# Graph transformer layer: edge aggregation, linear attention and a gated expert FFN

A Trainium2 kernel in raw Bass, and a series of changes to it. Each change is traced through the code, then its result is given.

The kernel walks the row tiles of `x` twice, with one instruction queue per engine and semaphores as the only order between them. The first walk (`walk1`) normalises each tile, builds the k features in `phi1` for the key-value sums, and interleaves the edge stages, in which pool gathers rows and scatter-adds messages into the DRAM tensor `agg`. The second walk (`walk2`) runs a software pipeline in which step t prepares tile t + 1, mixes tile t in `bank(4)` and `bank(5)`, and gates and feeds forward earlier tiles through `bank(6)` and `bank(7)`. In the second walk most matmul operands are split into high and low parts: act copies the high part out of PSUM and dve subtracts it to get the low part. Counts are written as `count_of(tile, per, k)`, that is tile index times increments per tile plus k, so every producer must raise its semaphore a fixed number of times per tile.

## The inputs

The reference program's inputs, by name, type and shape:

~~~text
x: float32 [10000, 1024]
src: int32 [2500]
dst: int32 [2500]
L0_gnn_W: float32 [1024, 1024]
L0_gnn_b: float32 [1024]
L0_mix_Wq: float32 [16, 64, 64]
L0_mix_Wk: float32 [16, 64, 64]
L0_mix_Wv: float32 [16, 64, 64]
L0_mix_Wo: float32 [1024, 1024]
L0_ffn_w_in: float32 [64, 1024]
L0_ffn_w_out: float32 [1024, 32]
L0_ffn_w1: float32 [64, 1024]
L0_ffn_w2: float32 [8, 1024, 32]
L0_ffn_wg: float32 [2, 1024]
L0_ffn_we: float32 [8, 1024]
L0_ffn_gb: float32 [2]
L0_ffn_eb: float32 [8]
~~~

## The kernel

This version passes the check below. Parts that the changes do not touch are left out, as marked.

~~~python
from contextlib import ExitStack
import concourse.bass as bass
from concourse import mybir
ALU = mybir.AluOpType
ACT = mybir.ActivationFunctionType
AX_X = mybir.AxisListType.X
F32 = mybir.dt.float32
F32R = mybir.dt.float32r
F16 = mybir.dt.float16
I32 = mybir.dt.int32
U32 = mybir.dt.uint32
P = 128
RING = 3
HALF = 512
LN_EPS = 1e-5
Z_EPS = 1e-6
Y_SCALE_MAX = 32.0
A_SCALE_MAX = float(2 ** 14)
W_TOP = float(2 ** 15)
BIG = 1e30
class Tile:
    def __init__(self, base, i=None):
# ... lines 23 to 26 left out
    def __add__(self, d):
        return Tile(self.base + d, self.i)
    def __sub__(self, d):
        return Tile(self.base - d, self.i)
    def within(self, count):
        return self.i is not None or 0 <= self.base < count
def count_of(tile, per, k):
    return tile.n * per + k
def carry(eng, cell):
    return eng.tensor_tensor(cell[0:1, 1:2], cell[0:1, 0:1], cell[0:1, 0:1], ALU.add)
def wait(eng, sem, value):
    if not isinstance(value, int) or value > 0:
        eng.wait_ge(sem, value)
def gps_layer(nc, x, src, dst, gnn_W, gnn_b, Wq, Wk, Wv, Wo, w_in, w_out, w1, w2, wg, we, gb, eb, out):
    N, D = x.shape
    E = src.shape[0]
    H, DH = Wq.shape[0], Wq.shape[1]
    HID = w_out.shape[1]
    NEXP = w2.shape[0]
    NGRP = wg.shape[0]
    EPG = NEXP // NGRP
    C = D // P
    CH = C // 2
    NTF, REM = N // P, N % P
    NT = NTF + 1
    EP = 125
    ET = E // EP
    FIN = 4 * HID + NGRP + NEXP
    assert D == 1024 and DH == 64 and H * DH == D and REM and E == EP * ET and EPG * NGRP == NEXP
    assert NGRP == 2 and HID == 32 and NEXP == 8
    G_ROWS = (NT + 1) * P
    PAD_SRC = N
# ... lines 59 to 62 left out
    P2_TURNS = (NTF - 2 - P2_FIRST) // RING
    agg = nc.dram_tensor("agg_rows", (G_ROWS, D), F32, kind="Internal").ap()
    dis_rows = nc.dram_tensor("deg_inv_sqrt", (NT, P), F32, kind="Internal").ap()
    ZF = (NT + 1)
    ZPARTS = 8
    zcuts = [ZF * k // ZPARTS for k in range(ZPARTS + 1)]
    with ExitStack() as ctx:
        def sb(name, shape, dt=F32):
            return ctx.enter_context(nc.sbuf_tensor(name, shape, dt))
        def sem(name):
            return ctx.enter_context(nc.semaphore(name))
# ... lines 74 to 90 left out
        XNW = C * (P + 1)
# ... lines 92 to 127 left out
        kvn = xn[:, :].rearrange("p (c n) -> p c n", c=C)
        kvnT = xn2[:, :].rearrange("p (c n) -> p c n", c=C)
        kvT = phi[:, :].rearrange("p (c n) -> p c n", c=C)
        pool_cell = sb("pool_cell", [1, 2])
        dve_cell = sb("dve_cell", [1, 2])
        ident = sb("ident", [P, P])
        ones = sb("ones", [P, P])
        below = sb("below", [P, P])
# ... lines 136 to 180 left out
        NSIL = 2 * HID
# ... lines 182 to 189 left out
        ps = ctx.enter_context(nc.psum_tensor("ps", [P, 8, HALF], F32))
        def bank(b):
            return ps[:, b, :]
# ... lines 193 to 219 left out
        x1T_ready = sem("x1T_ready")
        k_done = sem("k_done")
        kexp_done = sem("kexp_done")
        k_neg, q_neg = sem("k_neg"), sem("q_neg")
        phik_ready = sem("phik_ready")
        kv_done = sem("kv_done")
        e_cols = sem("e_cols")
        e_chain = sem("e_chain")
        e_gathered = sem("e_gathered")
        e_rstd = sem("e_rstd")
        e_summed = sem("e_summed")
        e_out = sem("e_out")
        e_carried = sem("e_carried")
        mid_dve = sem("mid_dve")
        mid_pe = sem("mid_pe")
        mid_act = sem("mid_act")
# ... lines 236 to 249 left out
        h_turned, h_hi, h_lo = sem("h_turned"), sem("h_hi"), sem("h_lo")
        q_done = sem("q_done")
        qexp_done = sem("qexp_done")
        phiq_ready = sem("phiq_ready")
        phik_scaled = sem("phik_scaled")
        z_chain = sem("z_chain")
        mix_done = sem("mix_done")
# ... lines 257 to 266 left out
        def rows_of(t):
            if t.i is None and t.base == NTF:
                return slice(NTF * P, N), REM
            return (bass.ds(t.n * P, P) if t.i is not None else slice(t.base * P, (t.base + 1) * P)), P
        def walk1(eng, step, edge):
            for t in range(P1_FIRST):
                step(Tile(t))
# ... lines 274 to 286 left out
            for t in range(first + RING * ET, NT):
                step(Tile(t))
        def walk2(eng, step):
            for t in range(-1, P2_FIRST):
                step(Tile(t))
            with eng.Fori(0, P2_TURNS) as i:
                for u in range(RING):
                    step(Tile(P2_FIRST + u, i))
            for t in range(P2_FIRST + RING * P2_TURNS, NT + 2):
                step(Tile(t))
        JOBS = ([("w", c, h) for c in range(C) for h in range(2)] + [("fin", c, 0) for c in range(C)]
                + [("wo", 0, h) for h in range(2)] + [("w2", g, h) for g in range(NGRP) for h in range(2)])
        NCONST = 10
        BD = 6
        PREP_HOT, PREP_DEG, PREP_DIST, PREP_MAX, PREP_POW, PREP_SCALE, PREP_OHN = 8, 9, 10, 11, 16, 17, 20
        MID_KVN, MID_MAX, MID_ROW, MID_SCALE, MID_ALL = 13, 23, 30, 31, 40
        GATE_EXP, GATE_N = 9, 27
        @block.sync
        def _(sp):
            sp.wait_ge(consts, NCONST)
            sp.dma_start(src_i[0:EP, :], src.rearrange("(p t) -> p t", t=ET)).then_inc(idx_loaded, 16)
            sp.dma_start(dst_i[0:EP, :], dst.rearrange("(p t) -> p t", t=ET)).then_inc(idx_loaded, 16)
            sp.dma_start(srcb[:, 0:EP, :], src.rearrange("(p t) -> p t", t=ET).partition_broadcast(P))\
              .then_inc(srcb_loaded, 16)
            sp.dma_start(wrows, gnn_W.rearrange("(o p) i -> p o i", p=P)).then_inc(w_loaded, 16)
            for w, t in ((Wq, wqbd), (Wk, wkbd), (Wv, wvbd[:, :, :])):
                two = w.rearrange("(c i) d e -> i d c e", i=2)
                for k in range(2):
                    sp.dma_start(t[k * DH:(k + 1) * DH, :, k * DH:(k + 1) * DH], two[k]).then_inc(bd_loaded, 16)
            def load1(t):
                r, n = rows_of(t)
                sp.dma_start(xin[t.slot][0:n, :], x[r, :]).then_inc(x1_loaded[t.slot], 16)
            for t in range(RING):
                load1(Tile(t))
            sp.dma_start(wcat1[0:2 * HID, :], w_in).then_inc(ffn_loaded, 16)
            sp.dma_start(wcat1[2 * HID:4 * HID, :], w1).then_inc(ffn_loaded, 16)
            sp.dma_start(wcat2[0:NGRP, :], wg).then_inc(ffn_loaded, 16)
            sp.dma_start(wcat2[NGRP:, :], we).then_inc(ffn_loaded, 16)
            for k in range(3):
                sp.dma_start(wout3[:, :, k * HID:(k + 1) * HID],
# ... lines 327 to 335 left out
            def step(t):
                if (t + RING).within(NT):
                    sp.wait_ge(xn1_ready, count_of(t, 1, 1))
                    load1(t + RING)
            def edge(i, part):
                pass
# ... lines 342 to 348 left out
            sp.wait_ge(xn1_ready, NT)
            sp.wait_ge(agg_zeroed, 16 * ZPARTS)
            sp.wait_ge(agg_added, 16 * ET)
            load2(Tile(0))
            def step(t):
                if (t + 2).within(NT):
                    wait(sp, xp_ready, count_of(t - 1, 2, 2))
                    wait(sp, y_turned, count_of(t - 1, 2, 2))
                    if t.base == 0:
                        sp.wait_ge(mid_pe, 5)
                    load2(t + 2)
                if (t - 2).within(NT):
                    sp.wait_ge(out_ready, count_of(t - 2, 2, 2))
                    r, n = rows_of(t - 2)
                    sp.dma_start(out[r, :], xp[(t - 2).slot][0:n, :]).then_inc(stored[(t - 2).slot], 16)
            walk2(sp, step)
            for s in range(RING):
                sp.wait_ge(stored[s], 16 * len(range(s, NT, RING)))
        @block.gpsimd
        def _(pool):
            pool.memset(src_i[:, :], PAD_SRC).then_inc(consts, 1)
            pool.memset(dst_i[:, :], 0).then_inc(consts, 1)
            pool.memset(srcb, PAD_SRC).then_inc(consts, 1)
            pool.memset(wqbd, 0.0).then_inc(consts, 1)
            pool.memset(wkbd, 0.0).then_inc(consts, 1)
            pool.memset(wvbd[:, :, :], 0.0).then_inc(consts, 1)
            pool.memset(ident[:, :], 0.0).then_inc(consts, 1)
            pool.memset(below[:, :], 1.0).then_inc(consts, 1)
            pool.memset(tri[:, :, :], 1.0).then_inc(consts, 1)
            pool.memset(pool_cell[:, :], 0.0).then_inc(consts, 1)
            pool.wait_ge(consts, NCONST)
            pool.affine_select(out=ident[:, :], in_=ident[:, :], compare_op=ALU.not_equal, fill=1.0, base=0,
                               pattern=[[-1, P]], channel_multiplier=1).then_inc(prep_pool, 1)
            pool.iota(iota_i[:, :], pattern=[[1, P]], base=0, channel_multiplier=0).then_inc(prep_pool, 1)
            pool.iota(dump_i[:, :], pattern=[[0, 1]], base=NT * P, channel_multiplier=1).then_inc(prep_pool, 1)
            pool.affine_select(out=below[:, :], in_=below[:, :], compare_op=ALU.is_gt, fill=0.0, base=0,
                               pattern=[[-1, P]], channel_multiplier=1).then_inc(prep_pool, 1)
# ... lines 386 to 399 left out
            def rstd1(t):
                pool.wait_ge(var1_ready, count_of(t, 1, 1))
                m = mv[t.slot]
                pool.tensor_tensor(m[:, 1:2], m[:, 1:2], mhalf[:, 0:1], ALU.pow).then_inc(rstd1_ready, 1)
                pool.wait_ge(rstd1_ready, count_of(t, 1, 1))
                pool.tensor_copy(mvt[:, bass.ds(t.n, 1), :], m[:, None, :]).then_inc(mv_kept, 1)
            rstd1(Tile(0))
            rstd1(Tile(1))
            pool.wait_ge(job_done, len(JOBS))
            def step(t):
                if (t + 2).within(NT):
                    rstd1(t + 2)
            def edge(i, part):
                if part == 0:
                    pool.wait_ge(e_cols, i * 3 + 1)
                    wait(pool, e_summed, i * 2)
                    wait(pool, e_carried, i * 2)
                    carry(pool, pool_cell).then_inc(e_carried, 1)
                    pool.indirect_dma_start(
                        out=xe[:, :], out_offset=None, in_=x,
                        in_offset=bass.IndirectOffsetOnAxis(ap=e_dst[:, :].bitcast(U32), axis=0),
                    ).then_inc(e_gathered, 16)
                if part == 1:
                    pool.wait_ge(e_chain, i * 11 + 9)
                    pool.tensor_tensor(e_mv[:, 1:2], e_mv[:, 1:2], mhalf[:, 0:1], ALU.pow).then_inc(e_rstd, 1)
                if part == RING:
                    pool.wait_ge(e_out, i * 2 + 2)
                    pool.wait_ge(e_chain, i * 11 + 6)
                    wait(pool, agg_added, i * 16)
                    pool.wait_ge(agg_zeroed, 16 * ZPARTS)
                    pool.wait_ge(e_carried, i * 2 + 1)
                    carry(pool, pool_cell).then_inc(e_carried, 1)
                    pool.indirect_dma_start(
                        out=agg, out_offset=bass.IndirectOffsetOnAxis(ap=e_idx[:, :].bitcast(U32), axis=0),
                        in_=msum[:, :], in_offset=None, compute_op=ALU.add,
                    ).then_inc(agg_added, 16)
            walk1(pool, step, edge)
            def step(t):
                if (t - 1).within(NT):
                    pool.wait_ge(ln2_chain, count_of(t - 1, 3, 3))
                    pool.tensor_tensor(mv2[:, 1:2], mv2[:, 1:2], mhalf[:, 0:1], ALU.pow).then_inc(rstd2_ready, 1)
                if (t + 1).within(NT):
                    n = t + 1
                    if t.base == -1:
                        pool.wait_ge(mid_act, 6)
                    for h in range(2):
                        pool.wait_ge(phiq_ready, count_of(n, 2, h + 1))
                        e = phi[:, h * HALF:(h + 1) * HALF]
                        pool.tensor_tensor(e, e, ksb[:, h * HALF:(h + 1) * HALF], ALU.mult)\
                            .then_inc(phik_scaled, 1)
                    pool.wait_ge(z_chain, count_of(n, 3, 3))
                    p3 = phi[:, :].rearrange("p (h d) -> p h d", d=DH)
                    pool.tensor_tensor(p3, p3, z16[:, :, None].to_broadcast([P, H, DH]), ALU.mult)\
                        .then_inc(a_ready, 1)
            walk2(pool, step)
        @block.scalar
        def _(act):
            act.wait_ge(consts_dve, 1)
            for k in range(ZPARTS):
                a, b = zcuts[k], zcuts[k + 1]
                act.dma_start(agg[a * P:b * P, :].rearrange("(p a) d -> p a d", p=P),
                              zeros[:, None, :].to_broadcast([P, b - a, D])).then_inc(agg_zeroed, 16)
            act.wait_ge(prep_dve, PREP_SCALE)
            for j, (kind, c, h) in enumerate(JOBS):
                act.wait_ge(job_done, j + 1)
# ... lines 465 to 471 left out
                else:
                    o = act.activation(w2_hi[:, c, h * HALF:(h + 1) * HALF], b, ACT.Copy)
                o.then_inc(job_hi, 1)
            def negative_exp(o, i, negated, done, count):
                act.activation(o, i, ACT.Relu, scale=-1.0).then_inc(negated, 1)
                act.wait_ge(negated, count)
                act.activation(o, o, ACT.Exp, scale=-1.0).then_inc(done, 1)
            def turn(t):
                for h in range(2):
                    act.wait_ge(x1_turned, count_of(t, 2, h + 1))
                    wait(act, k_done, count_of(t - 1, 2, h + 1))
                    act.activation(x1T[:, h * CH:(h + 1) * CH, :].rearrange("p c n -> p (c n)"), bank(h),
                                   ACT.Copy).then_inc(x1T_ready, 1)
            turn(Tile(0))
            def step(t):
                for h in range(2):
                    act.wait_ge(k_done, count_of(t, 2, h + 1))
                    wait(act, phik_ready, count_of(t - 1, 2, h + 1))
                    negative_exp(ex1[:, h * HALF:(h + 1) * HALF], bank(2 + h), k_neg, kexp_done, count_of(t, 2, h + 1))
                if (t + 1).within(NT):
                    turn(t + 1)
            def edge(i, part):
                if part == 2:
                    wait(act, agg_added, i * 16)
                    for h in range(2):
                        act.wait_ge(e_summed, i * 2 + 1 + h)
                        act.activation(msum[:, h * HALF:(h + 1) * HALF], bank(7), ACT.Copy).then_inc(e_out, 1)
            walk1(act, step, edge)
            act.wait_ge(mid_pe, 1)
            act.wait_ge(agg_added, 16 * ET)
            for h in range(2):
                act.activation(kvnT[:, h * CH:(h + 1) * CH, :].rearrange("p c n -> p (c n)"), bank(h),
                               ACT.Copy).then_inc(mid_act, 1)
            act.wait_ge(mid_pe, 2)
            for h in range(2):
                act.activation(kvT[:, h * CH:(h + 1) * CH, :].rearrange("p c n -> p (c n)"), bank(2 + h),
                               ACT.Copy).then_inc(mid_act, 1)
            act.wait_ge(mid_pe, 5)
            for h in range(2):
                act.activation(ksb[:, h * HALF:(h + 1) * HALF], bank(h), ACT.Copy).then_inc(mid_act, 1)
            act.wait_ge(mid_dve, MID_SCALE)
            for j in range(2 * C):
                act.wait_ge(m_done, j + 1)
                act.activation(m_hi[:, j // 2, (j % 2) * HALF:(j % 2 + 1) * HALF], bank(4 + j % 4), ACT.Copy,
                               scale=s_m).then_inc(m_hi_done, 1)
            def normalise(t):
                act.wait_ge(x2_loaded[t.slot], t.turn * 16 + 16)
                wait(act, x_turned, count_of(t - 1, 2, 2))
                wait(act, y_ready, count_of(t - 1, 1, 1))
                act.activation(xn[:, :], xin[t.slot][:, :], ACT.Identity, bias=nb[:, bass.ds(t.n, 1)],
                               scale=mvt[:, bass.ds(t.n, 1), 1:2].rearrange("p a b -> p (a b)"))\
                   .then_inc(xn_ready, 1)
            def high(t, turned, done, dest, scale=1.0):
                for h in range(2):
                    act.wait_ge(turned, count_of(t, 2, h + 1))
                    act.activation(dest[:, h * CH:(h + 1) * CH, :].rearrange("p c n -> p (c n)"), bank(h),
                                   ACT.Copy, scale=scale).then_inc(done, 1)
            act.wait_ge(mid_pe, 3)
            act.wait_ge(mid_dve, MID_ALL)
            normalise(Tile(0))
            def step(t):
                if (t + 1).within(NT):
                    n = t + 1
                    wait(act, fin_done, count_of(t - 2, 1, 1))
                    high(n, x_turned, x_hi, fT_hi)
                    wait(act, a_turned, count_of(t, 2, 2))
                    for h in range(2):
                        act.wait_ge(q_done, count_of(n, 2, h + 1))
                        negative_exp(phi[:, h * HALF:(h + 1) * HALF], bank(2 + h), q_neg, qexp_done,
                                     count_of(n, 2, h + 1))
                if (t - 1).within(NT):
                    if not (t + 1).within(NT):
                        act.wait_ge(q_done, 2 * NT)
                    else:
                        act.wait_ge(q_done, count_of(t + 1, 2, 2))
                    high(t - 1, n_turned, n_hi, fT_hi)
                if (t + 1).within(NT):
                    n = t + 1
                    wait(act, mix_done, count_of(t - 2, 2, 2))
                    high(n, y_turned, y_hi, yT_hi[n.slot], s_y)
                if (t - 1).within(NT):
                    p = t - 1
                    act.wait_ge(gate_chain, count_of(p, GATE_N, GATE_EXP))
                    act.activation(exb[:, :], exb[:, :], ACT.Exp).then_inc(gate_exp, 1)
                    act.wait_ge(h_turned, count_of(p, 1, 1))
                    wait(act, ffn_done, count_of(t - 2, 2, 2))
                    act.activation(hwT_hi[:, :, :].rearrange("p c n -> p (c n)"), ps[:, 7, 0:2 * P], ACT.Copy)\
                       .then_inc(h_hi, 1)
                    act.activation(sh3T[:, :], ps[0:3 * HID, 7, 2 * P:3 * P], ACT.Copy).then_inc(h_hi, 1)
                if (t + 1).within(NT):
                    high(t + 1, a_turned, a_hi, aT_hi[(t + 1).slot], s_a)
                if (t + 2).within(NT):
                    normalise(t + 2)
            walk2(act, step)
        @block.tensor
        def _(pe):
            def wide(b, per, c):
                return bank(b)[:, c * per:(c + 1) * per]
            pe.wait_ge(consts_dve, 3)
            pe.wait_ge(prep_pool, 1)
            pe.wait_ge(prep_dve, PREP_HOT)
# ... lines 573 to 575 left out
            pe.wait_ge(prep_pool, 7)
            pe.matmul(bank(2)[0:NT, 0:P], dis[:, :], ident[:, :], start=True, stop=True).then_inc(prep_pe, 1)
            pe.wait_ge(prep_dve, PREP_MAX)
            pe.matmul(bank(3)[0:1, 0:P], mx[:, 0:1], ident[:, :], start=True, stop=True).then_inc(prep_pe, 1)
            pe.wait_ge(prep_dve, PREP_POW)
            pe.matmul(bank(3)[:, 0:1], ones[0:1, :], row[0:1, 0:1], start=True, stop=True).then_inc(prep_pe, 1)
            pe.wait_ge(w_loaded, 16)
            for j, (kind, c, h) in enumerate(JOBS):
                if j >= 2:
# ... lines 585 to 612 left out
            def turn(t):
                pe.wait_ge(xn1_ready, count_of(t, 1, 1))
                for h in range(2):
                    wait(pe, x1T_ready, count_of(t - 1, 2, h + 1))
                    for c in range(CH):
                        mm = pe.transpose(wide(h, P, c), xn1[t.slot][:, h * CH + c, 0:P], ident[:, :])
                    mm.then_inc(x1_turned, 1)
# ... lines 620 to 630 left out
            def step(t):
                for h in range(2):
                    pe.wait_ge(x1T_ready, count_of(t, 2, h + 1))
                    wait(pe, phik_ready, count_of(t - 1, 2, h + 1))
                    for c in range(CH):
                        mm = pe.matmul(wide(2 + h, P, c), x1T[:, h * CH + c, :], wkbd[:, h * CH + c, :],
                                       start=True, stop=True)
                    mm.then_inc(k_done, 1)
                if (t + 1).within(NT):
                    turn(t + 1)
                if (t - 1).within(NT):
                    keyval(t - 1, P)
            def edge(i, part):
                if part == 2:
                    pe.wait_ge(e_chain, i * 11 + 11)
                    for h in range(2):
                        wait(pe, e_out, i * 2 + h)
                        pe.matmul(bank(7), same[:, :], xe[:, h * HALF:(h + 1) * HALF], start=True, stop=True)\
                          .then_inc(e_summed, 1)
# ... lines 650 to 677 left out
            def turn2(t, ready, what, turned, free, free_at):
                pe.wait_ge(ready, count_of(t, 1, 1))
                for h in range(2):
                    if free is not None:
                        wait(pe, free, free_at(h))
                    for c in range(CH):
                        mm = pe.transpose(wide(h, P, c), what[:, (h * CH + c) * P:(h * CH + c + 1) * P],
                                          ident[:, :])
                    mm.then_inc(turned, 1)
            def mix(t, part):
                h, quarter = part // 4, part % 4
                if quarter == 0:
                    wait(pe, mix_read, count_of(t - 1, 2, h + 1))
                    pe.wait_ge(y_lo, count_of(t, 2, 2))
                    if t.base == 0 and h == 0:
                        pe.wait_ge(m_lo_done, 2 * C)
                if quarter == 2:
                    pe.wait_ge(a_lo, count_of(t, 2, 2))
                s = t.slot
                hi, lo, u_hi, u_lo = ((yT_hi[s], yT_lo[s], w_hi, w_lo) if quarter < 2
                                      else (aT_hi[s], aT_lo[s], m_hi, m_lo))
                cols = slice(h * HALF, (h + 1) * HALF)
                for c in range((quarter % 2) * CH, (quarter % 2 + 1) * CH):
                    pe.matmul(bank(4 + h), hi[:, c, :], u_hi[:, c, cols], start=(quarter == 0 and c == 0),
                              stop=False)
                    pe.matmul(bank(4 + h), hi[:, c, :], u_lo[:, c, cols], start=False, stop=False)
                    mm = pe.matmul(bank(4 + h), lo[:, c, :], u_hi[:, c, cols], start=False,
                                   stop=(quarter == 3 and c == C - 1))
                if quarter == 3:
                    mm.then_inc(mix_done, 1)
            def thrice(o, l_hi, l_lo, r_hi, r_lo, start, stop):
                pe.matmul(o, l_hi, r_hi, start=start, stop=False)
                pe.matmul(o, l_hi, r_lo, start=False, stop=False)
                return pe.matmul(o, l_lo, r_hi, start=False, stop=stop)
            def step(t):
                now, prep, post = t.within(NT), (t + 1).within(NT), (t - 1).within(NT)
                n, p = t + 1, t - 1
                if now:
                    mix(t, 0)
                if prep:
                    if t.base == -1:
                        pe.wait_ge(mid_act, 6)
                    turn2(n, xn_ready, xn, x_turned, a_lo, lambda h: count_of(t, 2, h + 1))
                if now:
                    mix(t, 1)
                if prep:
                    for h in range(2):
                        pe.wait_ge(x_lo, count_of(n, 2, h + 1))
                        wait(pe, phiq_ready, count_of(t, 2, h + 1))
                        for c in range(CH):
                            cc = h * CH + c
# ... lines 729 to 738 left out
                if post:
                    pe.wait_ge(n_lo, count_of(p, 2, 2))
                    wait(pe, out_ready, count_of(t - 2, 2, 1))
                    for c in range(C):
                        mm = thrice(bank(6)[:, 0:FIN], fT_hi[:, c, :], fT_lo[:, c, :], fin_hi[:, c, :],
# ... lines 744 to 749 left out
                if now:
                    mix(t, 4)
                    mix(t, 5)
                if post:
                    pe.wait_ge(gate_chain, count_of(p, GATE_N, GATE_N))
                    wait(pe, out_ready, count_of(t - 2, 2, 2))
                    for g in range(NGRP):
                        pe.transpose(ps[:, 7, g * P:(g + 1) * P],
                                     hw[:, g * EPG:(g + 1) * EPG, :].rearrange("p e h -> p (e h)"), ident[:, :])
                    pe.matmul(ps[0:3 * HID, 7, 2 * P:3 * P], sh3[:, :].bitcast(F32), ident[:, :],
                              start=True, stop=True).then_inc(h_turned, 1)
                if now:
                    mix(t, 6)
                if prep:
                    turn2(n, a_ready, phi, a_turned, y_lo, lambda h: count_of(n, 2, h + 1))
                if now:
                    mix(t, 7)
                if post:
                    pe.wait_ge(h_hi, count_of(p, 2, 2))
                    pe.wait_ge(h_lo, count_of(p, 1, 1))
                    for h in range(2):
                        cols = slice(h * HALF, (h + 1) * HALF)
                        for g in range(NGRP):
                            thrice(bank(6 + h), hwT_hi[:, g, :], hwT_lo[:, g, :], w2_hi[:, g, cols],
                                   w2_lo[:, g, cols], g == 0, False)
                        pe.matmul(bank(6 + h), sh3T[:, :], wo3[:, cols], start=False, stop=True)\
                          .then_inc(ffn_done, 1)
            walk2(pe, step)
        @block.vector
        def _(dve):
            def chain(s, start=0):
                state = [start]
                def do(inst):
                    inst.then_inc(s, 1)
                    state[0] = state[0] + 1
                    dve.wait_ge(s, state[0])
                return do, state
            dve.memset(zeros, 0.0).then_inc(consts_dve, 1)
            dve.memset(bdmask[:, :], 0.0).then_inc(consts_dve, 1)
            dve.memset(ones[:, :], 1.0).then_inc(consts_dve, 1)
            dve.wait_ge(consts_dve, 2)
            for k in range(2):
                dve.memset(bdmask[k * DH:(k + 1) * DH, k * DH:(k + 1) * DH], 1.0).then_inc(consts_dve, 1)
            dve.memset(pen_a[:, 0:EPG], -BIG).then_inc(consts_dve, 1)
            dve.memset(pen_a[:, EPG:], BIG).then_inc(consts_dve, 1)
            dve.memset(pen_b[:, 0:EPG], 0.0).then_inc(consts_dve, 1)
            dve.memset(pen_b[:, EPG:], -BIG).then_inc(consts_dve, 1)
            dve.memset(row[:, :], 0.0).then_inc(consts_dve, 1)
            dve.memset(dve_cell[:, :], 0.0).then_inc(consts_dve, 1)
            do, at = chain(prep_dve)
            dve.wait_ge(consts_dve, 11)
            dve.wait_ge(prep_pool, 6)
            dve.wait_ge(idx_loaded, 32)
            do(dve.tensor_copy(src_f[:, :], src_i[:, :]))
# ... lines 804 to 819 left out
            def max_abs(o, i):
                return dve.tensor_reduce(o, i, AX_X, ALU.max, apply_absolute_value=True)
            def power_of_two(do, v, factor, top):
# ... lines 823 to 825 left out
                do(dve.tensor_scalar(v.bitcast(I32), v.bitcast(I32), 0x7F800000, None, ALU.bitwise_and))
            dve.wait_ge(w_loaded, 16)
            do(max_abs(mx[:, 0:1], wrows.rearrange("p o i -> p (o i)")))
            assert at[0] == PREP_MAX
# ... lines 830 to 852 left out
            dve.wait_ge(wq_split, 1)
            dve.tensor_tensor(wq_lo[:, :, :], wqbd, wq_hi[:, :, :].bitcast(F32), ALU.subtract).then_inc(wq_split, 1)
            dve.wait_ge(dis_gathered, 16 * 2 * ET)
            do(dve.tensor_tensor(norm[:, :], dis_src[:, :], dis_dst[:, :], ALU.mult))
# ... lines 857 to 863 left out
            def statistics(t):
                dve.wait_ge(x1_loaded[t.slot], t.turn * 16 + 16)
                wait(dve, mv_kept, count_of(t - RING, 1, 1))
                for h in range(2):
                    o = dve.bn_stats(stats[:, h, :], xin[t.slot][:, h * HALF:(h + 1) * HALF])
                m = mv[t.slot]
                o.then_inc(stats1_done, 1)
                dve.wait_ge(stats1_done, count_of(t, 2, 1))
                carry(dve, dve_cell)
                dve.bn_aggr(m[:, :], stats[:, :, :]).then_inc(stats1_done, 1)
                dve.wait_ge(stats1_done, count_of(t, 2, 2))
                dve.tensor_scalar(m[:, 1:2], m[:, 1:2], LN_EPS, None, ALU.add).then_inc(var1_ready, 1)
            def normal(t):
                dve.wait_ge(rstd1_ready, count_of(t, 1, 1))
                wait(dve, kv_done, count_of(t - RING, 1, 1))
                m = mv[t.slot]
                dve.tensor_scalar(xn1[t.slot][:, :, 0:P], xin[t.slot][:, :].rearrange("p (c f) -> p c f", c=C),
                                  m[:, 0:1], m[:, 1:2], ALU.subtract, ALU.mult).then_inc(xn1_ready, 1)
            statistics(Tile(0))
            statistics(Tile(1))
            normal(Tile(0))
            def step(t):
                if (t + 2).within(NT):
                    statistics(t + 2)
                if (t + 1).within(NT):
                    normal(t + 1)
                for h in range(2):
                    cols = slice(h * HALF, (h + 1) * HALF)
                    dve.wait_ge(kexp_done, count_of(t, 2, h + 1))
                    dve.scalar_tensor_tensor(phi1[t.slot][:, cols], bank(2 + h), 0.0, ex1[:, cols], ALU.max, ALU.add)\
                       .then_inc(phik_ready, 1)
            def edge(i, part):
                def col(k):
                    return e_sc[:, k:k + 1]
                src_c, norm_c, dup_c, gap_c, rn_c = [col(k) for k in range(5)]
                if part == 0:
                    one = bass.ds(i, 1)
                    dve.tensor_copy(e_dst[:, :], dst_i[:, one]).then_inc(e_cols, 1)
                    dve.tensor_copy(src_c, src_f[:, one]).then_inc(e_cols, 1)
                    dve.tensor_copy(norm_c, norm[:, one]).then_inc(e_cols, 1)
                    dve.wait_ge(e_cols, i * 3 + 3)
                    wait(dve, e_summed, i * 2)
                    do, _ = chain(e_chain, i * 11)
                    do(dve.tensor_scalar(same[:, :], srcb[:, :, one].rearrange("p e o -> p (e o)"), src_c, None,
                                         ALU.is_equal))
                    do(dve.tensor_tensor(same_t[:, :], same[:, :], below[:, :], ALU.mult))
                    do(dve.tensor_reduce(dup_c, same_t[:, :], AX_X, ALU.add))
                    do(dve.tensor_scalar(dup_c, dup_c, 1.0, None, ALU.min))
                    do(dve.tensor_scalar(gap_c, dump_f[:, :], src_c, None, ALU.subtract))
                    wait(dve, agg_added, i * 16)
                    do(dve.tensor_scalar(e_idx[:, :], dup_c, gap_c, src_c, ALU.mult, ALU.add))
                if part == 1:
                    dve.wait_ge(e_gathered, i * 16 + 16)
                    do, _ = chain(e_chain, i * 11 + 6)
                    dve.bn_stats(e_stats[:, 0, :], xe[:, 0:HALF])
                    do(dve.bn_stats(e_stats[:, 1, :], xe[:, HALF:D]))
                    carry(dve, dve_cell)
                    do(dve.bn_aggr(e_mv[:, :], e_stats[:, :, :]))
                    do(dve.tensor_scalar(e_mv[:, 1:2], e_mv[:, 1:2], LN_EPS, None, ALU.add))
                if part == 2:
                    dve.wait_ge(e_rstd, i + 1)
                    do, _ = chain(e_chain, i * 11 + 9)
                    do(dve.tensor_tensor(rn_c, e_mv[:, 1:2], norm_c, ALU.mult))
                    do(dve.tensor_scalar(xe[:, :], xe[:, :], e_mv[:, 0:1], rn_c, ALU.subtract, ALU.mult))
# ... lines 928 to 973 left out
            def low(t, hi_done, done, hi, lo, scale=None):
                for h in range(2):
                    dve.wait_ge(hi_done, count_of(t, 2, h + 1))
                    o = lo[:, h * CH:(h + 1) * CH, :].rearrange("p c n -> p (c n)")
                    g = hi[:, h * CH:(h + 1) * CH, :].rearrange("p c n -> p (c n)")
                    if scale is None:
                        i = dve.tensor_tensor(o, bank(h), g.bitcast(F32), ALU.subtract)
                    else:
                        i = dve.scalar_tensor_tensor(o, bank(h), scale, g, ALU.mult, ALU.subtract)
                    i.then_inc(done, 1)
            def mixed(t, h):
                cols = slice(h * HALF, (h + 1) * HALF)
                x_ = xp[t.slot][:, cols]
                dve.wait_ge(mix_done, count_of(t, 2, h + 1))
                if t.i is not None or t.turn >= 1:
                    dve.wait_ge(stored[t.slot], t.turn * 16)
                dve.scalar_tensor_tensor(x_, bank(4 + h), t_inv, xin[t.slot][:, cols], ALU.mult, ALU.add)\
                   .then_inc(mix_read, 1)
                dve.wait_ge(mix_read, count_of(t, 2, h + 1))
                dve.scalar_tensor_tensor(x_, bias_b[:, cols], rowsum[:, bass.ds(t.n, 1)], x_, ALU.mult, ALU.add)\
                   .then_inc(xp_ready, 1)
                dve.wait_ge(xp_ready, count_of(t, 2, h + 1))
                return dve.bn_stats(stats2[:, h, :], x_)
            def gate_in(p):
                do, at = chain(gate_chain, count_of(p, GATE_N, 0))
                f = bank(6)
                dve.wait_ge(fin_done, count_of(p, 1, 1))
                do(dve.tensor_tensor(lg[:, :], f[:, 4 * HID:FIN], gbias[:, :], ALU.add))
                do(dve.tensor_scalar(gs[:, 0:1], lg[:, 1:2], lg[:, 0:1], None, ALU.subtract))
                do(dve.tensor_scalar(gs[:, 1:2], gs[:, 0:1], 0.0, None, ALU.is_gt))
                do(dve.scalar_tensor_tensor(exb[:, 0:1], gs[:, 0:1], -1.0, gs[:, 0:1], ALU.mult, ALU.min))
                do(dve.scalar_tensor_tensor(v8[:, :], pen_a[:, :], gs[:, 1:2], pen_b[:, :], ALU.mult, ALU.add))
                do(dve.tensor_tensor(v8[:, :], v8[:, :], lg[:, NGRP:], ALU.add))
                do(dve.tensor_reduce(gs[:, 2:3], v8[:, :], AX_X, ALU.max))
                do(dve.tensor_scalar(exb[:, 1 + NSIL:], v8[:, :], gs[:, 2:3], None, ALU.subtract))
                do(dve.tensor_scalar(exb[:, 1:1 + NSIL].rearrange("p (k h) -> p k h", k=2),
                                     f[:, 0:4 * HID].rearrange("p (k h) -> p k h", k=2)[:, :, 0:HID],
                                     -1.0, 80.0, ALU.mult, ALU.min))
            def gate_out(p):
# ... lines 1013 to 1032 left out
                do(dve.tensor_scalar(rank[:, :], rank[:, :], gs[:, 5:6], None, ALU.mult))
                wait(dve, h_turned, count_of(p - 1, 1, 1))
                do(dve.tensor_tensor(hw[:, :, :], hs[:, None, HID:].to_broadcast([P, NEXP, HID]),
                                     rank[:, :, None].to_broadcast([P, NEXP, HID]), ALU.mult))
# ... lines 1037 to 1039 left out
            def step(t):
                now, prep, post = t.within(NT), (t + 1).within(NT), (t - 1).within(NT)
                n, p = t + 1, t - 1
                if (t - 2).within(NT):
                    for h in range(2):
                        o = xp[(t - 2).slot][:, h * HALF:(h + 1) * HALF]
                        dve.wait_ge(ffn_done, count_of(t - 2, 2, h + 1))
                        dve.tensor_tensor(o, bank(6 + h), o, ALU.add).then_inc(out_ready, 1)
                if post:
                    mixed(p, 1).then_inc(ln2_chain, 1)
                    dve.wait_ge(ln2_chain, count_of(p, 3, 1))
                    carry(dve, dve_cell)
                    dve.bn_aggr(mv2[:, :], stats2[:, :, :]).then_inc(ln2_chain, 1)
                    dve.wait_ge(ln2_chain, count_of(p, 3, 2))
                    dve.tensor_scalar(mv2[:, 1:2], mv2[:, 1:2], LN_EPS, None, ALU.add).then_inc(ln2_chain, 1)
                if prep:
                    low(n, x_hi, x_lo, fT_hi, fT_lo)
                if post:
                    dve.wait_ge(rstd2_ready, count_of(p, 1, 1))
                    wait(dve, n_turned, count_of(t - 2, 2, 2))
                    dve.tensor_scalar(xn2[:, :], xp[p.slot][:, :], mv2[:, 0:1], mv2[:, 1:2], ALU.subtract,
                                      ALU.mult).then_inc(xn2_ready, 1)
                if prep:
                    dve.wait_ge(g_loaded[n.slot], n.turn * 16 + 16)
                    dve.scalar_tensor_tensor(gin[n.slot], xn[:, :], dis2[:, bass.ds(n.n, 1)], gin[n.slot],
                                             ALU.mult, ALU.add).then_inc(y_ready, 1)
                if post:
                    low(p, n_hi, n_lo, fT_hi, fT_lo)
                if prep:
                    for h in range(2):
                        cols = slice(h * HALF, (h + 1) * HALF)
                        dve.wait_ge(qexp_done, count_of(n, 2, h + 1))
                        dve.scalar_tensor_tensor(phi[:, cols], bank(2 + h), 0.0, phi[:, cols], ALU.max, ALU.add)\
                           .then_inc(phiq_ready, 1)
                    low(n, y_hi, y_lo, yT_hi[n.slot], yT_lo[n.slot], s_y)
                if post:
                    gate_in(p)
                if prep:
                    dve.wait_ge(phik_scaled, count_of(n, 2, 2))
                    dve.tensor_reduce(z16[:, :], phi[:, :].rearrange("p (h d) -> p h d", d=DH), AX_X, ALU.add)\
                       .then_inc(z_chain, 1)
                    dve.wait_ge(z_chain, count_of(n, 3, 1))
                    dve.tensor_scalar(z16[:, :], z16[:, :], Z_EPS, None, ALU.add).then_inc(z_chain, 1)
                    dve.wait_ge(z_chain, count_of(n, 3, 2))
                    dve.reciprocal(z16[:, :], z16[:, :]).then_inc(z_chain, 1)
                if post:
                    gate_out(p)
                if now:
                    mixed(t, 0)
                if post:
                    dve.wait_ge(h_hi, count_of(p, 2, 2))
                    dve.tensor_tensor(hwT_lo[:, :, :].rearrange("p c n -> p (c n)"), ps[:, 7, 0:2 * P],
                                      hwT_hi[:, :, :].rearrange("p c n -> p (c n)").bitcast(F32), ALU.subtract)\
                       .then_inc(h_lo, 1)
                if prep:
                    low(n, a_hi, a_lo, aT_hi[n.slot], aT_lo[n.slot], s_a)
            walk2(dve, step)
_INS = ['x', 'src', 'dst', 'L0_gnn_W', 'L0_gnn_b', 'L0_mix_Wq', 'L0_mix_Wk', 'L0_mix_Wv', 'L0_mix_Wo',
        'L0_ffn_w_in', 'L0_ffn_w_out', 'L0_ffn_w1', 'L0_ffn_w2', 'L0_ffn_wg', 'L0_ffn_we', 'L0_ffn_gb', 'L0_ffn_eb']
def kernel(**inputs):
# ... lines 1100 to 1105 left out
    for name in _INS:
        a = _np.ascontiguousarray(inputs[name])
        arrays[f"in_{name}_dram"] = a
        args.append(nc.dram_tensor(f"in_{name}_dram", a.shape, _mybir.dt.from_np(a.dtype), kind="ExternalInput").ap())
    shape = inputs["x"].shape
    args.append(nc.dram_tensor("out_0_dram", shape, _mybir.dt.float32, kind="ExternalOutput").ap())
# ... lines 1112 to 1115 left out
~~~

## The check

Each version is built for the chip and then run in the instruction-level simulator with its race detector on. The run must end, and the outputs must be finite and agree with the reference within bounds. A version can fail by a data race (a PSUM bank conflict among them), a semaphore race, a deadlock, NaN or inf, wrong values, a read of memory that it has not written, or a refusal by the build. The simulator fills memory that was never written with NaN and refuses most reads of bytes that still belong to an earlier tile.

## Change 1, to the kernel above

~~~diff
--- before.py
+++ after.py
@@ -487,7 +487,7 @@
                 for h in range(2):
                     act.wait_ge(k_done, count_of(t, 2, h + 1))
                     wait(act, phik_ready, count_of(t - 1, 2, h + 1))
-                    negative_exp(ex1[:, h * HALF:(h + 1) * HALF], bank(2 + h), k_neg, kexp_done, count_of(t, 2, h + 1))
+                    act.activation(ex1[:, h * HALF:(h + 1) * HALF], bank(2 + h), ACT.Exp).then_inc(kexp_done, 1)
                 if (t + 1).within(NT):
                     turn(t + 1)
             def edge(i, part):
@@ -537,8 +537,8 @@
                     wait(act, a_turned, count_of(t, 2, 2))
                     for h in range(2):
                         act.wait_ge(q_done, count_of(n, 2, h + 1))
-                        negative_exp(phi[:, h * HALF:(h + 1) * HALF], bank(2 + h), q_neg, qexp_done,
-                                     count_of(n, 2, h + 1))
+                        act.activation(phi[:, h * HALF:(h + 1) * HALF], bank(2 + h), ACT.Exp)\
+                           .then_inc(qexp_done, 1)
                 if (t - 1).within(NT):
                     if not (t + 1).within(NT):
                         act.wait_ge(q_done, 2 * NT)
~~~

For both the k and the q features, the change replaces the two-pass `negative_exp` (`Relu`, then `Exp`) by one `Exp` activation read straight from `bank(2 + h)`. Two things are to be checked: whether `kexp_done` and `qexp_done` still rise once per half when `ex1` and `phi` are written, and whether `max(x, 0)` plus the stored exponential equals the intended feature map for either sign of x.

Per half, act waits for `k_done` and for `phik_ready` of the tile before, and the new line then writes half of `ex1` with `.then_inc(kexp_done, 1)`. `negative_exp` also raised its `done` semaphore once per half, from its `Exp`, while its `Relu` raised only `k_neg`. That is two increments per tile against dve's `count_of(t, 2, h + 1)`. The q side has the same two on `qexp_done`, so the counts agree.

`negative_exp` formed r = max(-x, 0) and then exp(-r), which is exp(x) below 0 and 1 from 0 upward. Dve's `ALU.max`, `ALU.add` step adds max(x, 0), so a feature was exp(x) or x + 1. The new `ex1` and `phi` hold exp(x) for every x. At x = -1 both versions give 0.368. At x = 3 dve now forms 3 + 20.09 = 23.09 where 4 is meant.

This factor depends on the element, so `z16`, one number per row and head, cannot divide it out. Positive projections distort the attention output.

Verdict: it gives wrong values.

Result: the version gave wrong values.

~~~text
output 0 (10000, 1024): relative error 1.822e+00 (under 2e-2 is asked for); farthest at (3040, 573): -12.948101043701172 for 196.81005859375
~~~

## Change 2, to the kernel above

~~~diff
--- before.py
+++ after.py
@@ -537,8 +537,8 @@
                     wait(act, a_turned, count_of(t, 2, 2))
                     for h in range(2):
                         act.wait_ge(q_done, count_of(n, 2, h + 1))
-                        negative_exp(phi[:, h * HALF:(h + 1) * HALF], bank(2 + h), q_neg, qexp_done,
-                                     count_of(n, 2, h + 1))
+                        act.activation(phi[:, h * HALF:(h + 1) * HALF], bank(2 + h), ACT.Exp)\
+                           .then_inc(qexp_done, 1)
                 if (t - 1).within(NT):
                     if not (t + 1).within(NT):
                         act.wait_ge(q_done, 2 * NT)
~~~

In the second walk, the change replaces `negative_exp` on the q features by a single `Exp` activation from `bank(2 + h)` into `phi`, and leaves the k features as they were. Two things are to be checked: whether `phi` after the `ALU.max`, `ALU.add` step is the feature map the reference applies to q for either sign, and whether `qexp_done` keeps the counts dve waits for.

The replaced call computed `ACT.Relu` with `scale=-1.0` and then `ACT.Exp` with `scale=-1.0`, which is exp(-max(-x, 0)). Dve then forms max(x, 0) plus that value: exp(x) for negative x and x + 1 otherwise. The k side keeps this map through `ex1`. The new line stores exp(x) in `phi` for both signs, so dve forms x + exp(x) for positive x. At x = 2 that is 2 + 7.39 = 9.39 in place of 3, while x = 0 still gives 1.

Pool multiplies `phi` by `ksb`, and dve sums each head into `z16` and takes the reciprocal. With equal `ksb`, two elements at x = 2 and x = 0 should receive weights 0.75 and 0.25. They now receive 0.904 and 0.096, so the normalisation does not cancel the error.

For the counts, the single `Exp` raises `qexp_done` once per half, two per tile, as dve's `count_of(n, 2, h + 1)` asks. Nothing stalls, and the attention term is computed from wrong q features.

Verdict: it gives wrong values.

Result: the version gave wrong values.

~~~text
output 0 (10000, 1024): relative error 1.276e+00 (under 2e-2 is asked for); farthest at (9513, 516): 109.68072509765625 for -80.82357025146484
~~~

## Change 3, to the kernel above

~~~diff
--- before.py
+++ after.py
@@ -63,9 +63,10 @@
     P2_TURNS = (NTF - 2 - P2_FIRST) // RING
     agg = nc.dram_tensor("agg_rows", (G_ROWS, D), F32, kind="Internal").ap()
     dis_rows = nc.dram_tensor("deg_inv_sqrt", (NT, P), F32, kind="Internal").ap()
-    ZF = (NT + 1)
-    ZPARTS = 8
-    zcuts = [ZF * k // ZPARTS for k in range(ZPARTS + 1)]
+    P1_BEFORE = P1_FIRST + RING * P1_A
+    ZSTEP = min(4, (NT + 1) // P1_BEFORE)
+    ZPREP = NT + 1 - ZSTEP * P1_BEFORE
+    ZPARTS = 1 + P1_BEFORE
     with ExitStack() as ctx:
         def sb(name, shape, dt=F32):
             return ctx.enter_context(nc.sbuf_tensor(name, shape, dt))
@@ -455,10 +456,9 @@
         @block.scalar
         def _(act):
             act.wait_ge(consts_dve, 1)
-            for k in range(ZPARTS):
-                a, b = zcuts[k], zcuts[k + 1]
-                act.dma_start(agg[a * P:b * P, :].rearrange("(p a) d -> p a d", p=P),
-                              zeros[:, None, :].to_broadcast([P, b - a, D])).then_inc(agg_zeroed, 16)
+            act.wait_ge(w_loaded, 16)
+            act.dma_start(agg[0:ZPREP * P, :].rearrange("(p a) d -> p a d", p=P),
+                          zeros[:, None, :].to_broadcast([P, ZPREP, D])).then_inc(agg_zeroed, 16)
             act.wait_ge(prep_dve, PREP_SCALE)
             for j, (kind, c, h) in enumerate(JOBS):
                 act.wait_ge(job_done, j + 1)
@@ -490,6 +490,10 @@
                     negative_exp(ex1[:, h * HALF:(h + 1) * HALF], bank(2 + h), k_neg, kexp_done, count_of(t, 2, h + 1))
                 if (t + 1).within(NT):
                     turn(t + 1)
+                if t.base < P1_BEFORE:
+                    act.dma_start(agg[bass.ds((t.n * ZSTEP + ZPREP) * P, ZSTEP * P), :]
+                                  .rearrange("(p a) d -> p a d", p=P),
+                                  zeros[:, None, :].to_broadcast([P, ZSTEP, D])).then_inc(agg_zeroed, 16)
             def edge(i, part):
                 if part == 2:
                     wait(act, agg_added, i * 16)
@@ -530,6 +534,12 @@
             act.wait_ge(mid_dve, MID_ALL)
             normalise(Tile(0))
             def step(t):
+                if (t - 2).within(NT):
+                    act.wait_ge(h_turned, count_of(t - 2, 1, 1))
+                    wait(act, ffn_done, count_of(t - 3, 2, 2))
+                    act.activation(hwT_hi[:, :, :].rearrange("p c n -> p (c n)"), ps[:, 7, 0:2 * P], ACT.Copy)\
+                       .then_inc(h_hi, 1)
+                    act.activation(sh3T[:, :], ps[0:3 * HID, 7, 2 * P:3 * P], ACT.Copy).then_inc(h_hi, 1)
                 if (t + 1).within(NT):
                     n = t + 1
                     wait(act, fin_done, count_of(t - 2, 1, 1))
@@ -553,11 +563,6 @@
                     p = t - 1
                     act.wait_ge(gate_chain, count_of(p, GATE_N, GATE_EXP))
                     act.activation(exb[:, :], exb[:, :], ACT.Exp).then_inc(gate_exp, 1)
-                    act.wait_ge(h_turned, count_of(p, 1, 1))
-                    wait(act, ffn_done, count_of(t - 2, 2, 2))
-                    act.activation(hwT_hi[:, :, :].rearrange("p c n -> p (c n)"), ps[:, 7, 0:2 * P], ACT.Copy)\
-                       .then_inc(h_hi, 1)
-                    act.activation(sh3T[:, :], ps[0:3 * HID, 7, 2 * P:3 * P], ACT.Copy).then_inc(h_hi, 1)
                 if (t + 1).within(NT):
                     high(t + 1, a_turned, a_hi, aT_hi[(t + 1).slot], s_a)
                 if (t + 2).within(NT):
@@ -1040,11 +1045,6 @@
             def step(t):
                 now, prep, post = t.within(NT), (t + 1).within(NT), (t - 1).within(NT)
                 n, p = t + 1, t - 1
-                if (t - 2).within(NT):
-                    for h in range(2):
-                        o = xp[(t - 2).slot][:, h * HALF:(h + 1) * HALF]
-                        dve.wait_ge(ffn_done, count_of(t - 2, 2, h + 1))
-                        dve.tensor_tensor(o, bank(6 + h), o, ALU.add).then_inc(out_ready, 1)
                 if post:
                     mixed(p, 1).then_inc(ln2_chain, 1)
                     dve.wait_ge(ln2_chain, count_of(p, 3, 1))
@@ -1052,6 +1052,11 @@
                     dve.bn_aggr(mv2[:, :], stats2[:, :, :]).then_inc(ln2_chain, 1)
                     dve.wait_ge(ln2_chain, count_of(p, 3, 2))
                     dve.tensor_scalar(mv2[:, 1:2], mv2[:, 1:2], LN_EPS, None, ALU.add).then_inc(ln2_chain, 1)
+                if (t - 2).within(NT):
+                    dve.wait_ge(h_hi, count_of(t - 2, 2, 2))
+                    dve.tensor_tensor(hwT_lo[:, :, :].rearrange("p c n -> p (c n)"), ps[:, 7, 0:2 * P],
+                                      hwT_hi[:, :, :].rearrange("p c n -> p (c n)").bitcast(F32), ALU.subtract)\
+                       .then_inc(h_lo, 1)
                 if prep:
                     low(n, x_hi, x_lo, fT_hi, fT_lo)
                 if post:
@@ -1063,6 +1068,11 @@
                     dve.wait_ge(g_loaded[n.slot], n.turn * 16 + 16)
                     dve.scalar_tensor_tensor(gin[n.slot], xn[:, :], dis2[:, bass.ds(n.n, 1)], gin[n.slot],
                                              ALU.mult, ALU.add).then_inc(y_ready, 1)
+                if (t - 2).within(NT):
+                    for h in range(2):
+                        o = xp[(t - 2).slot][:, h * HALF:(h + 1) * HALF]
+                        dve.wait_ge(ffn_done, count_of(t - 2, 2, h + 1))
+                        dve.tensor_tensor(o, bank(6 + h), o, ALU.add).then_inc(out_ready, 1)
                 if post:
                     low(p, n_hi, n_lo, fT_hi, fT_lo)
                 if prep:
@@ -1072,6 +1082,8 @@
                         dve.scalar_tensor_tensor(phi[:, cols], bank(2 + h), 0.0, phi[:, cols], ALU.max, ALU.add)\
                            .then_inc(phiq_ready, 1)
                     low(n, y_hi, y_lo, yT_hi[n.slot], yT_lo[n.slot], s_y)
+                if now:
+                    mixed(t, 0)
                 if post:
                     gate_in(p)
                 if prep:
@@ -1084,13 +1096,6 @@
                     dve.reciprocal(z16[:, :], z16[:, :]).then_inc(z_chain, 1)
                 if post:
                     gate_out(p)
-                if now:
-                    mixed(t, 0)
-                if post:
-                    dve.wait_ge(h_hi, count_of(p, 2, 2))
-                    dve.tensor_tensor(hwT_lo[:, :, :].rearrange("p c n -> p (c n)"), ps[:, 7, 0:2 * P],
-                                      hwT_hi[:, :, :].rearrange("p c n -> p (c n)").bitcast(F32), ALU.subtract)\
-                       .then_inc(h_lo, 1)
                 if prep:
                     low(n, a_hi, a_lo, aT_hi[n.slot], aT_lo[n.slot], s_a)
             walk2(dve, step)
~~~

The change spreads the zeroing of `agg` over the first walk and delays the `h_hi`, `h_lo` and `out_ready` work on act and dve within the second walk, also moving `mixed(t, 0)` earlier. Two things are to be checked: whether `zeros` stays zero until the last `agg` DMA has read it, and whether the PE's waits on `h_hi` and `h_lo` can be met in the new queue order.

`dve.memset(zeros, 0.0)` gives the first increment of `consts_dve`, which act awaits before any zeroing. Each DMA reading `zeros` adds 16 to `agg_zeroed`: one for `ZPREP` blocks, then one of `ZSTEP` blocks for each of `P1_BEFORE` tiles. That makes `ZPARTS` DMAs over `ZPREP + ZSTEP * P1_BEFORE = NT + 1` blocks. Pool's scatter and sp's `load2(Tile(0))` await `16 * ZPARTS`; by the Trainium skill's DMA page only the full count means all data has landed, so these waits still close every read of `zeros`. No printed line writes under the name `zeros` after the memset, and in the passing kernel any later write of its storage had to be ordered behind `agg_zeroed`, the one semaphore that these DMAs raise.

PE step t raises `h_turned` for p = t - 1 before `mix(t, 6)` and awaits `h_hi` and `h_lo` after `mix(t, 7)`. Act copies p at the head of step t + 1. Getting there takes `a_turned` and `x_turned` of t + 1, already issued by the PE, `y_ready` of t + 1 from dve's step t, the load of t + 2, and `ffn_done` of t - 2, from PE step t - 1.

Dve subtracts p in step t + 1 behind `mixed(t, 1)`, whose `mix_done` comes from `mix(t, 7)`. Its `ffn_done` wait for p stands after that subtraction, so both PE waits are met.

Verdict: it passes the check.

Result: the version passed the check.

## Change 4, on top of change 3

~~~diff
--- before.py
+++ after.py
@@ -715,16 +715,34 @@
                 pe.matmul(o, l_hi, r_lo, start=False, stop=False)
                 return pe.matmul(o, l_lo, r_hi, start=False, stop=stop)
             def step(t):
-                now, prep, post = t.within(NT), (t + 1).within(NT), (t - 1).within(NT)
-                n, p = t + 1, t - 1
+                now, prep, post, last = t.within(NT), (t + 1).within(NT), (t - 1).within(NT), (t - 2).within(NT)
+                n, p, o = t + 1, t - 1, t - 2
                 if now:
                     mix(t, 0)
+                if last:
+                    pe.wait_ge(gate_chain, count_of(o, GATE_N, GATE_N))
+                    wait(pe, out_ready, count_of(t - 3, 2, 2))
+                    for g in range(NGRP):
+                        pe.transpose(ps[:, 7, g * P:(g + 1) * P],
+                                     hw[:, g * EPG:(g + 1) * EPG, :].rearrange("p e h -> p (e h)"), ident[:, :])
+                    pe.matmul(ps[0:3 * HID, 7, 2 * P:3 * P], sh3[:, :].bitcast(F32), ident[:, :],
+                              start=True, stop=True).then_inc(h_turned, 1)
                 if prep:
                     if t.base == -1:
                         pe.wait_ge(mid_act, 6)
                     turn2(n, xn_ready, xn, x_turned, a_lo, lambda h: count_of(t, 2, h + 1))
                 if now:
                     mix(t, 1)
+                if last:
+                    pe.wait_ge(h_hi, count_of(o, 2, 2))
+                    pe.wait_ge(h_lo, count_of(o, 1, 1))
+                    for h in range(2):
+                        cols = slice(h * HALF, (h + 1) * HALF)
+                        for g in range(NGRP):
+                            thrice(bank(6 + h), hwT_hi[:, g, :], hwT_lo[:, g, :], w2_hi[:, g, cols],
+                                   w2_lo[:, g, cols], g == 0, False)
+                        pe.matmul(bank(6 + h), sh3T[:, :], wo3[:, cols], start=False, stop=True)\
+                          .then_inc(ffn_done, 1)
                 if prep:
                     for h in range(2):
                         pe.wait_ge(x_lo, count_of(n, 2, h + 1))
@@ -755,30 +773,12 @@
                 if now:
                     mix(t, 4)
                     mix(t, 5)
-                if post:
-                    pe.wait_ge(gate_chain, count_of(p, GATE_N, GATE_N))
-                    wait(pe, out_ready, count_of(t - 2, 2, 2))
-                    for g in range(NGRP):
-                        pe.transpose(ps[:, 7, g * P:(g + 1) * P],
-                                     hw[:, g * EPG:(g + 1) * EPG, :].rearrange("p e h -> p (e h)"), ident[:, :])
-                    pe.matmul(ps[0:3 * HID, 7, 2 * P:3 * P], sh3[:, :].bitcast(F32), ident[:, :],
-                              start=True, stop=True).then_inc(h_turned, 1)
                 if now:
                     mix(t, 6)
                 if prep:
                     turn2(n, a_ready, phi, a_turned, y_lo, lambda h: count_of(n, 2, h + 1))
                 if now:
                     mix(t, 7)
-                if post:
-                    pe.wait_ge(h_hi, count_of(p, 2, 2))
-                    pe.wait_ge(h_lo, count_of(p, 1, 1))
-                    for h in range(2):
-                        cols = slice(h * HALF, (h + 1) * HALF)
-                        for g in range(NGRP):
-                            thrice(bank(6 + h), hwT_hi[:, g, :], hwT_lo[:, g, :], w2_hi[:, g, cols],
-                                   w2_lo[:, g, cols], g == 0, False)
-                        pe.matmul(bank(6 + h), sh3T[:, :], wo3[:, cols], start=False, stop=True)\
-                          .then_inc(ffn_done, 1)
             walk2(pe, step)
         @block.vector
         def _(dve):
~~~

The change moves the PE's transposes of `hw` and `sh3` and its FFN matmuls one step later, to tile `t - 2`, between the early `mix` parts. Two things are to be checked: whether the waits on `h_turned`, `h_hi`, `h_lo` and `ffn_done` form no cycle across the engines, and whether `bank(6)` is free of unread values at each new write by the FFN and `FIN` matmuls.

In PE step t, o = t - 2. The waits on `gate_chain` of o and `out_ready` of t - 3 are served by dve's step t - 1, and the PE then raises `h_turned`. Act takes it at the head of step t, needing also `ffn_done` of t - 3 from PE step t - 1, and raises `h_hi` twice. Dve reaches its subtraction after `mixed(p, 1)`, whose `mix_done` came from PE step t - 1, and raises `h_lo`.

Between the two PE blocks, `turn2` needs `xn_ready` of n and `a_lo` of t, both from step t - 1. The PE then raises `ffn_done`, which dve awaits only after `h_lo` and `y_ready`. Every link points to earlier work, so no circle closes.

When the FFN writes `bank(6)`, it holds the `FIN` result of o. Dve read that inside the chain the PE awaited to `GATE_N` = 27. When `FIN` of p writes it, the PE has awaited `out_ready` at `count_of(t - 2, 2, 1)`, raised by dve's add that reads the first half. Both writes find the bank read out.

Verdict: it passes the check.

Result: the version passed the check.
